# A change to a kernel

A Trainium2 kernel in raw Bass for eight cores. Each change is traced through the code before it is run; then its result is given, and at the end why.

## The inputs

From the reference program:

~~~python
kernel_name = 'mk_seq_preln_d2_jaxref_r8_b1bc8b'
~~~

The reference program's inputs, by name, type and shape, before any split over the cores:

~~~text
L0_attn_x: float32 [8, 256, 128]
L0_attn_Wqkv: float32 [128, 384]
L0_attn_Wproj: float32 [128, 128]
L0_attn_cascade_w: float32 [15]
L0_ffn_w1_w: float32 [512, 128]
L0_ffn_w1_s: float32 [512]
L0_ffn_w2_w: float32 [512, 128]
L0_ffn_w2_s: float32 [512]
L0_ffn_h1_w: float32 [512, 512]
L0_ffn_h1_s: float32 [512]
L0_ffn_h2_w: float32 [512, 512]
L0_ffn_h2_s: float32 [512]
L0_ffn_w3_w: float32 [128, 512]
L0_ffn_w3_s: float32 [128]
L1_attn_W_q: float32 [128, 128]
L1_attn_W_k: float32 [128, 128]
L1_attn_W_v: float32 [128, 128]
L1_attn_W_o: float32 [128, 128]
L1_attn_R: float32 [8, 16]
L1_ffn_gate_w: float32 [128, 8]
L1_ffn_gate_b: float32 [8]
L1_ffn_w1: float32 [8, 128, 512]
L1_ffn_w3: float32 [8, 128, 512]
L1_ffn_w2: float32 [8, 512, 128]
~~~

## The kernel

This version passes the check below. Parts that the changes do not touch are left out, as marked.

~~~python
from contextlib import ExitStack
import numpy as np
import concourse.bass as bass
from concourse import mybir
ALU = mybir.AluOpType
ACT = mybir.ActivationFunctionType
F32 = mybir.dt.float32
BF16 = mybir.dt.bfloat16
I32 = mybir.dt.int32
AX = mybir.AxisListType
P = 128
NCORES, T, D = 8, 256, 128
TB = T // P
BANK = 512
H, HD = 16, 8
# ... lines 16 to 21 left out
HG = 4
NG = H // HG
E = 8
# ... lines 25 to 43 left out
class LayerNorm:
# ... lines 45 to 47 left out
    def vector(self, dve):
# ... lines 49 to 60 left out
        nc.vector.tensor_scalar(twice, r.norm_moments[:, :, 1], EPS, 4.0, ALU.add, ALU.mult).then_inc(sems.var_ready, 1)
# ... lines 62 to 67 left out
        for tb in range(TB):
            nc.vector.tensor_scalar(root[:, tb:tb + 1], deviation[:, tb:tb + 1], inverse[:, tb:tb + 1], guess[:, tb:tb + 1],
                                    ALU.mult, ALU.add).then_inc(sems.refined, 1)
        for tb in range(TB):
            dve.wait_ge(sems.refined, TB * turn + tb + 1)
            nc.vector.tensor_scalar(r.xn[:, tb, :], self.rows[tb], r.norm_moments[:, tb, 0:1], root[:, tb:tb + 1],
                                    ALU.subtract, ALU.mult).then_inc(sems.normed, 1)
        dve.wait_ge(sems.turned, TB * turn + 2)
        nc.vector.tensor_copy(r.xnT[:, P:T], self.tp[:, 1, 0:P])
    def tensor(self, pe):
# ... lines 78 to 80 left out
        for tb in range(TB):
            pe.wait_ge(sems.normed, TB * turn + tb + 1)
            nc.tensor.transpose(self.tp[:, tb, 0:P], r.xn[:, tb, :], r.ident[:]).then_inc(sems.turned, 1)
# ... lines 84 to 121 left out
def mask_queries(nc, pool, r, first, last):
    pool.wait_ge(r.attn_w_loaded, 16 * 4)
    for h in range(first, last):
        nc.gpsimd.tensor_scalar(r.queries[:, h, :], r.qT[:], r.head_rows[:, h:h + 1], 1.0, ALU.mult,
                                ALU.mult).then_inc(r.masked, 1)
def project_rotated(nc, r):
    with ExitStack() as ctx:
        def sem(name):
            return ctx.enter_context(nc.semaphore(f"p0_{name}"))
# ... lines 131 to 135 left out
        projected, multiplied, rotated, values_ready = (sem(n) for n in ("projected", "multiplied", "rotated", "values_ready"))
# ... lines 137 to 150 left out
        def _(dve):
            dve.wait_ge(r.rot_loaded, 16)
            for s in range(2):
                dve.wait_ge(projected, s + 1)
                nc.vector.tensor_tensor(straight[:, s, :], pp[:, 2 * s, 0:T], r.rot[:, s, 0, :], ALU.mult).then_inc(multiplied, 1)
                nc.vector.tensor_tensor(crossed[:, s, :], pp[:, 2 * s + 1, 0:T], r.rot[:, s, 1, :],
                                        ALU.mult).then_inc(multiplied, 1)
                dve.wait_ge(multiplied, 2 * s + 2)
                nc.vector.tensor_tensor((r.qT, r.kT)[s][:], straight[:, s, :], crossed[:, s, :], ALU.add).then_inc(rotated, 1)
# ... lines 160 to 169 left out
def cascade_attention(nc, r, a):
    with ExitStack() as ctx:
        def sb(name, shape, dt=F32):
            return ctx.enter_context(nc.sbuf_tensor(f"ca_{name}", shape, dt))
        def sem(name):
            return ctx.enter_context(nc.semaphore(f"ca_{name}"))
# ... lines 176 to 187 left out
        attn = sb("attn", [P, TB, D])
        attnT = sb("attnT", [P, TB, P])
        ps = ctx.enter_context(nc.psum_tensor("ca_ps", [P, 2, BANK], F32))
# ... lines 191 to 194 left out
        (scored, scores_copied, bias_ready, maxed, exped, inverted, mixed, turned, probT_copied, weighed,
         all_inverted, normed, attn_turned, attnT_copied) = (sem(n) for n in (
# ... lines 197 to 218 left out
        def _(pe):
            def score(h):
# ... lines 221 to 223 left out
                for tb in range(TB):
# ... lines 225 to 227 left out
                    last = nc.tensor.matmul(ps[:, h % 2, mine], r.ident_b[:], r.causal[:], start=False, stop=True,
# ... lines 229 to 237 left out
            def turn(h):
# ... lines 239 to 241 left out
                for i in range(3):
                    last = nc.tensor.transpose(pt[:, h % 2, i * P:(i + 1) * P], prob[:, h % 2, i * P:(i + 1) * P], r.ident[:])
                last.then_inc(turned, 1)
            def weigh(h):
                pe.wait_ge(probT_copied, h + 1)
                own = slice(h * HD, (h + 1) * HD)
# ... lines 248 to 270 left out
            for tb in range(TB):
                nc.tensor.matmul(pf[:, tb, 0:D], r.ident[:], r.x[:, tb, :], start=True, stop=False)
            for tb in range(TB):
                pe.wait_ge(normed, tb + 1)
                nc.tensor.transpose(pt[:, tb, 0:P], attn[:, tb, :], r.ident[:]).then_inc(attn_turned, 1)
# ... lines 276 to 280 left out
        def _(act):
            def copy_scores(h):
                act.wait_ge(scored, h + 1)
                if h >= 2:
                    act.wait_ge(maxed, TB * (h - 1))
                nc.scalar.activation(scores[:, h % 2, :], ps[:, h % 2, 0:P + T], ACT.Copy, scale=-1.0).then_inc(scores_copied, 1)
            def exps(h):
                for n, tb in enumerate(ORDER):
                    act.wait_ge(maxed, TB * h + n + 1)
# ... lines 290 to 302 left out
        def _(dve):
            def peak(h):
# ... lines 305 to 307 left out
                for tb in ORDER:
                    if h:
                        nc.vector.tensor_tensor_reduce(biased[:, h % 2, AT[tb]], scores[:, h % 2, AT[tb]], pb[:, 0:KEYS[tb]],
                                                       op0=ALU.add, op1=ALU.min, scale=1.0, scalar=2 * BIG,
                                                       accum_out=nmax[:, h % 2, tb:tb + 1]).then_inc(maxed, 1)
                    else:
                        nc.vector.tensor_scalar(biased[:, 0, AT[tb]], scores[:, 0, AT[tb]], 0.0, None, ALU.add, ALU.min,
                                                accum_out=nmax[:, 0, tb:tb + 1]).then_inc(maxed, 1)
            def mixing(h):
                for n, tb in enumerate(ORDER):
# ... lines 318 to 320 left out
                    nc.vector.tensor_tensor(mix[:, h % 2, tb:tb + 1], rden[:, h % 2, tb:tb + 1], r.cascade_t[:, h:h + 1],
                                            ALU.mult).then_inc(mixed, 1)
# ... lines 323 to 338 left out
            for tb in range(TB):
                nc.vector.tensor_tensor(attn[:, tb, :].rearrange("p (h d) -> p h d", d=HD), po[:, tb, :, :],
                                        rall[:, tb, :].unsqueeze(2).broadcast_to((P, H, HD)), ALU.mult).then_inc(normed, 1)
# ... lines 342 to 345 left out
def feed_forward(nc, r):
    with ExitStack() as ctx:
        def sb(name, shape, dt=F32):
            return ctx.enter_context(nc.sbuf_tensor(f"ff_{name}", shape, dt))
        def sem(name):
            return ctx.enter_context(nc.semaphore(f"ff_{name}"))
# ... lines 352 to 356 left out
        up, gated, first, summed, gelued, out_ready = (sem(n) for n in "up gated first summed gelued out_ready".split())
# ... lines 358 to 360 left out
        def _(pe):
# ... lines 362 to 381 left out
            for k in range(HT):
                pe.wait_ge(gelued, HT + k + 1)
                for tb in range(TB):
                    last = nc.tensor.matmul(po[:, tb, 0:D], hid[:, 2, k, tb * P:(tb + 1) * P], r.w3T[:, k, :],
                                            start=(k == 0), stop=(k == HT - 1))
                    if k == HT - 1:
                        last.then_inc(out_ready, 1)
# ... lines 389 to 404 left out
        def _(dve):
            dve.wait_ge(r.ff_w_loaded, 16 * 10)
            for f in range(HT):
                dve.wait_ge(gated, f + 1)
                nc.vector.scalar_tensor_tensor(hid[:, 0, f, :], pu[:, f, T:2 * T], r.s2[:, f:f + 1], gate[:, f % 2, :],
                                               ALU.mult, ALU.mult).then_inc(first, 1)
            for tb in range(TB):
                dve.wait_ge(out_ready, tb + 1)
                nc.vector.tensor_tensor(r.x[:, tb, :], r.x[:, tb, :], po[:, tb, 0:D], ALU.add).then_inc(r.x_made, 1)
            norm.vector(dve)
def project_hashed(nc, r):
    with ExitStack() as ctx:
        def sem(name):
            return ctx.enter_context(nc.semaphore(f"p1_{name}"))
# ... lines 419 to 421 left out
        projected, q_ready, hashed, signed = (sem(n) for n in "projected q_ready hashed signed".split())
# ... lines 423 to 439 left out
        def _(dve):
# ... lines 441 to 446 left out
            for tb in range(TB):
                dve.wait_ge(signed, tb + 1)
                nc.vector.tensor_scalar(r.bits[:, tb, :, 1, :], r.bits[:, tb, :, 0, :], -1.0, 1.0, ALU.mult, ALU.add)
def clustered_attention(nc, r):
    with ExitStack() as ctx:
        def sb(name, shape, dt=F32):
            return ctx.enter_context(nc.sbuf_tensor(f"cl_{name}", shape, dt))
        def sem(name):
            return ctx.enter_context(nc.semaphore(f"cl_{name}"))
        def per_group(name):
            return [sem(f"{name}{g}") for g in range(NG)]
        rounds = ITERS + 1
        LAG = 2
        steps = [(n, n % NG) for n in range(rounds * NG)]
# ... lines 461 to 464 left out
        least = sb("least", [P, NG, TB * HG])
# ... lines 466 to 470 left out
        GIVEN = HG * (HD + 1)
        cent_own = sb("cent_own", [P, H * CP])
        cl_size = sb("cl_size", [P, NG])
        cl_rsize = sb("cl_rsize", [P, NG])
        scale = sb("scale", [P, NG])
        top_logit = sb("top_logit", [P, NG, 2])
        total = sb("total", [P, NG, 2])
        ex = sb("ex", [P, NG, T])
        work = sb("work", [P, NG, T])
        best = sb("best", [P, NG, TOP])
        mass = sb("mass", [P, NG])
        base = sb("base", [P, NG, T])
        baseT = sb("baseT", [P, NG, T])
        labelT_f = sb("labelT_f", [P, NG, T])
        given = sb("given", [P, NG, HG, HD + 1])
        peak = sb("peak", [P, NG, GP])
# ... lines 487 to 490 left out
        picked = sb("picked", [P, TB, HG, HD])
        attn = sb("attn", [P, TB, D])
        attnT = sb("attnT", [P, TB, P])
        ps = ctx.enter_context(nc.psum_tensor("cl_ps", [P, 2, BANK], F32))
        pst = ctx.enter_context(nc.psum_tensor("cl_pst", [P, 2, BANK], F32))
        pm = ctx.enter_context(nc.psum_tensor("cl_pm", [P, NG, T], BF16))
# ... lines 497 to 499 left out
        pbase = ctx.enter_context(nc.psum_tensor("cl_pbase", [P, BANK], F32))
        bits_at = (pm[:, :, 0:P], pw[:].rearrange("p b t -> p (b t)").bitcast(BF16).rearrange("p (g t) -> p g t", g=NG)[:, :, 0:P])
        pn = po_bank[:]
        pl = (ps[:, 1, 0:T], pst[:, 0, 0:T], pst[:, 1, 0:T], pw[:, 1, :])
        pd = (pbase[:, 0:T], pw[:, 0, :])
        tokens_at = slice(3 * P, 3 * P + NG)
        def group_labels(g, tb):
            return r.label[:, tb, g * HG:(g + 1) * HG, :].rearrange("p h c -> p (h c)")
        rest_at, given_at = (slice(T, T + HG * HD), slice(T + HG * HD, T + HG * HD + TB * GIVEN))
        (labelled, counted, filled_ready, moved, totalled, inverted, far, scaled, by_token, leasts, split_steps, stored, bits_turned,
         bits_copied, by_tokens, q1_ready, v_ready) = (sem(n) for n in (
             "labelled counted filled_ready moved totalled inverted far scaled by_token leasts split_steps stored bits_turned "
# ... lines 512 to 525 stand in the diff
        norm = LayerNorm(nc, r, 3, ps, po_bank[:], pst)
        @block.tensor
        def _(pe):
            def clear_counts():
                for b in range(2):
                    nc.tensor.matmul(ps[:, b, 0:2 * P], r.warm[:, 0:P], r.warm[:, 0:2 * P], start=True, stop=True)
            def count(n, g):
                if n >= NG:
                    pe.wait_ge(labelled, n - NG + 1)
                elif n >= 2:
                    pe.wait_ge(moved, n - 1)
                    pe.wait_ge(inverted, n - 1)
                for tb in range(TB):
                    for j in range(HG):
                        at = slice(j * CP, j * CP + C)
                        nc.tensor.matmul(ps[j * CP:(j + 1) * CP, n % 2, at],
                                         r.bits[:, tb, g * HG + j, :, :].rearrange("p e i -> p (e i)"), r.label[:, tb, g * HG + j, 0:C],
                                         start=(tb == 0), stop=(tb == TB - 1), skip_group_check=True)
                    for j in range(HG):
                        at = slice(P + j * CP, P + j * CP + C)
                        last = nc.tensor.matmul(ps[j * CP:(j + 1) * CP, n % 2, at], r.ones_b[:], r.label[:, tb, g * HG + j, 0:C],
                                                start=False, stop=(tb == TB - 1), skip_group_check=True)
                last.then_inc(counted, 1)
            def total(n, g):
                pe.wait_ge(moved, n + 1)
                nc.tensor.matmul(ps[:, n % 2, 2 * P:2 * P + 1], spread[:, g, :, :].rearrange("p j c -> p (j c)"), r.share_b[:],
# ... lines 552 to 555 left out
            def turn_distance(n):
# ... lines 557 to 559 left out
                for tb in range(TB):
                    last = nc.tensor.transpose(pst[:, n % 2, tb * P:(tb + 1) * P], far_rows[:, n % 2, tb * P:(tb + 1) * P], r.ident[:])
                last.then_inc(by_token, 1)
            def turn_bits():
                for tb in range(TB):
                    for g in range(NG):
# ... lines 566 to 583 left out
            def tally(g):
                for tb in range(TB):
                    last = nc.tensor.matmul(ps[:, 0, tokens_at][:, g:g + 1], group_labels(g, tb), r.ones_b[:, 0:1],
# ... lines 587 to 590 left out
                    last = nc.tensor.transpose(pm[:, g, tb * P:(tb + 1) * P], group_labels(g, tb), r.ident_b[:])
                last.then_inc(labels_turned, 1)
            def logits(g):
                pe.wait_ge(cent_ready, g + 1)
                if g == 0:
                    pe.wait_ge(inverted, len(steps))
                if g in (1, 2):
# ... lines 598 to 628 stand in the diff
                    last = nc.tensor.matmul(ps[:, h % 2, tb * T:(tb + 1) * T], r.qs[:, h, tb * P:(tb + 1) * P], r.ks[:, h, :],
                                            start=True, stop=True)
                last.then_inc(scored, 1)
            def turn_parts(g):
                pe.wait_ge(parts_ready, g + 1)
                if g:
# ... lines 635 to 638 left out
            def scoreT(h):
                if h in BY_VECTOR:
                    pe.wait_ge(rows_moved, BY_VECTOR.index(h) + 1)
                else:
                    pe.wait_ge(rows_ready, h + 1 - sum(b < h for b in BY_VECTOR))
                if h >= 2:
                    pe.wait_ge(exped, h - 1)
                for kb in range(TB):
                    last = nc.tensor.matmul(pst[:, h % 2, kb * T:(kb + 1) * T], r.ks[:, h, kb * P:(kb + 1) * P], r.qs[:, h, :],
                                            start=True, stop=True)
                last.then_inc(scoredT, 1)
# ... lines 650 to 658 left out
            def turn_out(g):
                pe.wait_ge(outT_copied, g + 1)
                if g:
                    pe.wait_ge(picked_ready, g)
                for tb in range(TB):
                    last = nc.tensor.transpose(po[:, tb, :, :].rearrange("p j c -> p (j c)"), outT[:, g % 2, tb * P:(tb + 1) * P],
                                               r.ident[:])
# ... lines 666 to 668 left out
            for n, g in steps:
# ... lines 670 to 672 left out
                if n >= 1:
                    total(*steps[n - 1])
# ... lines 675 to 687 left out
            total(*steps[-1])
# ... lines 689 to 699 left out
            for g in range(1, NG):
                pe.wait_ge(labelled, final + g + 1)
                sum_queries(g)
            for g in range(1, NG):
                tally(g)
            pe.wait_ge(labelT_copied, 1)
            for g in range(1, NG):
                turn_labels(g)
            logits(1)
            keep_warm(nc, r, pbase[:], 7)
# ... lines 710 to 712 left out
            turn_base(0)
# ... lines 714 to 722 left out
            scoreT(0)
            scoreT(1)
# ... lines 725 to 727 left out
            scoreT(2)
            value(0)
            score(7)
            scoreT(3)
            turn_parts(1)
            pe.wait_ge(softmaxed, NG)
# ... lines 734 to 736 left out
            scoreT(4)
            scoreT(5)
            score(8)
            give(0)
            score(9)
            scoreT(6)
            turn_base(1)
            scoreT(7)
# ... lines 745 to 750 left out
            value(1)
            scoreT(8)
            scoreT(9)
            score(14)
            score(15)
            give(1)
            scoreT(10)
            turn_out(1)
# ... lines 759 to 777 stand in the diff
            keep_warm(nc, r, pw[:].rearrange("p b t -> p (b t)"), 5)
            for tb in range(TB):
                pe.wait_ge(out_ready, NG)
                nc.tensor.transpose(ps[:, tb, 0:P], attn[:, tb, :], r.ident[:]).then_inc(featuresT, 1)
            for tb in range(TB):
                pe.wait_ge(features_copied, TB)
# ... lines 784 to 786 left out
        def _(act):
            def fill(n):
                act.wait_ge(counted, n + 1)
                nc.scalar.activation(filled[:, n % 2, :, :], ps[:, n % 2, P:2 * P].rearrange("p (j c) -> p j c", c=CP)[:, :, 0:C],
# ... lines 791 to 796 left out
            def softmax(g):
                act.wait_ge(scale_ready, 1 if g == 0 else 2)
                act.wait_ge(logit_maxed, g + 1)
                nc.scalar.activation(ex[:, g, :], pl[g], ACT.Exp, bias=top_logit[:, g, 1:2], scale=scale[:, g:g + 1],
                                     accum_out=total[:, g, 0:1]).then_inc(softmaxed, 1)
            def finish(g):
                act.wait_ge(total_inverted, g + 1)
                act.wait_ge(topped[g], 1)
                nc.scalar.activation(base[:, g, :], work[:, g, :], ACT.Relu, scale=total[:, g, 1:2]).then_inc(base_ready, 1)
            def copy_labels(first, last):
                act.wait_ge(labels_turned, last)
                nc.scalar.activation(labelT_f[:, first:last, :], pm[:, first:last, :], ACT.Copy).then_inc(labelT_copied, 1)
            def copy_base(g):
                act.wait_ge(base_turned, g + 1)
                nc.scalar.activation(baseT[:, g, :], pbase[:, 0:T], ACT.Copy).then_inc(base_copied, 1)
            def keep(g):
                act.wait_ge(gave, g + 1)
                dst = r.base_out[:, :, g * HG:(g + 1) * HG, :].rearrange("p t j d -> p t (j d)")
                nc.scalar.activation(dst, pbase[:, given_at].rearrange("p (t n) -> p t n", t=TB), ACT.Copy).then_inc(kept, 1)
# ... lines 816 to 820 left out
            def raise_bars(g, heads):
                act.wait_ge(topped[g], 1)
                for j in heads:
                    own = slice(j * CP, j * CP + C)
                    nc.scalar.activation(r.ks[own, g * HG + j, :], work[own, g, :], ACT.Copy, scale=-BIG, bias=-BIG).then_inc(bars, 1)
# ... lines 826 to 835 left out
            for n, g in steps:
# ... lines 837 to 844 left out
                if n == LAG + 2:
                    act.wait_ge(by_tokens, 2)
                    nc.scalar.activation(r.v32[:, :, :, 0:HD],
# ... lines 848 to 854 left out
            copy_labels(1, NG)
            softmax(1)
            raise_bars(0, (0, 1))
            finish(0)
            raise_bars(0, (2,))
            softmax(2)
            raise_bars(0, (3,))
            copy_base(0)
            copy_rows(0)
            copy_rows(1)
            raise_bars(1, (0, 1))
            exps(0)
            copy_rows(2)
            exps(1)
            copy_rows(3)
# ... lines 870 to 888 stand in the diff
            exps(8)
            exps(9)
            keep(1)
            exps(10)
# ... lines 893 to 909 stand in the diff
        @block.gpsimd
        def _(pool):
            def split_part(s, i):
                src = (r.q1T, r.k1T, r.q1)[s][:]
                to = [parts[:, s, m, :] if s < 2 else r.qtok[:, m, :, :].rearrange("p t d -> p (t d)") for m in range(3)]
                if i:
                    pool.wait_ge(split_steps, 4 * s + i)
                elif s == 2:
# ... lines 918 to 925 left out
                for i in range(4):
                    split_part(s, i)
            def place_labels(g):
                pool.wait_ge(labelT_copied, 1 if g == 0 else 2)
                for j in range(HG):
                    own = slice(j * CP, (j + 1) * CP)
# ... lines 932 to 954 stand in the diff
                sp.wait_ge(split_steps, 4 * (s + 1))
                sp.dma_start(r.parts_dram[s].rearrange("a p t -> p a t"), parts[:, s, :, :]).then_inc(stored, 16)
            sp.wait_ge(stored, 16 * 2)
            sp.wait_ge(r.stacks_cleared, 2)
            for s, (dst, slots) in enumerate(((r.qs, Q_SLOTS), (r.ks, K_SLOTS))):
                for i, part in enumerate(slots):
                    for j in range(HG):
                        at = QK_AT[j] + i * HD
                        sp.dma_start(dst[at:at + HD, j::HG, :], r.parts_dram[s, part].rearrange(
                            "(g j d) t -> j d g t", j=HG, d=HD)[j]).then_inc(r.stacks_loaded, 16)
        @block.vector
        def _(dve):
            def move(n, g):
                dve.wait_ge(filled_ready, n + 1)
                nc.vector.copy_predicated(spread[:, g, :, 0:C], filled[:, n % 2, :, :].bitcast(I32),
                                          ps[:, n % 2, 0:P].rearrange("p (j c) -> p j c", c=CP)[:, :, 0:C]).then_inc(moved, 1)
            def invert(n):
                dve.wait_ge(totalled, n + 1)
                nc.vector.reciprocal(rsize[:, n % 2:n % 2 + 1], ps[:, n % 2, 2 * P:2 * P + 1]).then_inc(inverted, 1)
# ... lines 974 to 984 left out
            def centroids(g):
                dve.wait_ge(summed, 1 if g == 0 else NG)
                own = slice(g * W, (g + 1) * W)
                nc.vector.tensor_tensor(cent_own[:, own], pn[:, own], r.head_mask[:, own], ALU.mult).then_inc(cent_ready, 1)
            def count_tokens(first, last):
                dve.wait_ge(tallied, last)
                nc.vector.tensor_scalar(cl_size[:, first:last], ps[:, 0, tokens_at][:, first:last], 1.0, None,
# ... lines 992 to 995 left out
            def scales(first, last):
                dve.wait_ge(size_inverted, 1 if first == 0 else 2)
                nc.vector.tensor_scalar(scale[:, first:last], cl_rsize[:, first:last], SCALE, None, ALU.mult).then_inc(scale_ready, 1)
# ... lines 999 to 1001 left out
            def scale_top(g):
                dve.wait_ge(peaked, g + 1)
                dve.wait_ge(scale_ready, 1 if g == 0 else 2)
                nc.vector.tensor_tensor(top_logit[:, g, 1:2], top_logit[:, g, 0:1], scale[:, g:g + 1],
                                        ALU.mult).then_inc(logit_maxed, 1)
            def invert_total(g):
                dve.wait_ge(softmaxed, g + 1)
                nc.vector.reciprocal(total[:, g, 1:2], total[:, g, 0:1]).then_inc(total_inverted, 1)
            def largest(g, i):
# ... lines 1011 to 1014 left out
                nc.vector.max(best[:, g, i * 8:(i + 1) * 8], (work if i else ex)[:, g, :]).then_inc(taken[g], 1)
            def take_out(g, i):
                dve.wait_ge(taken[g], 2 * i + 1)
                nc.vector.match_replace(work[:, g, :], best[:, g, i * 8:(i + 1) * 8], (work if i else ex)[:, g, :], -1.0).then_inc(
                    topped[g] if i == ROUNDS - 1 else taken[g], 1)
            def take(g, n):
                (largest, take_out)[n % 2](g, n // 2)
# ... lines 1022 to 1035 stand in the diff
                dve.wait_ge(scored, h + 1)
                nc.vector.tensor_reduce(peak[:, g, j * TB:(j + 1) * TB], ps[:, h % 2, :].rearrange("p (b t) -> p b t", b=TB), AX.X, ALU.max,
                                        negate=True).then_inc(maxed, 1)
            def first_part(g):
                dve.wait_ge(maxed, (g + 1) * HG)
                nc.vector.tensor_copy(r.label[:, :, g * HG:(g + 1) * HG, C].rearrange("p t j -> p j t"),
                                      peak[:, g, :].rearrange("p (j t) -> p j t", t=TB)).then_inc(peak_split, 1)
# ... lines 1043 to 1046 left out
                                        ALU.subtract).then_inc(parts_ready, 1)
            def move_rows(h):
                g, j = h // HG, h % HG
                dve.wait_ge(turned, g + 1)
                own = slice(j * CP, (j + 1) * CP)
                nc.vector.tensor_copy(r.qs[own, h, :], pm[own, 0, :]).then_inc(rows_moved, 1)
            def invert_den(g):
# ... lines 1054 to 1075 stand in the diff
                if n >= LAG:
                    nearest(*steps[n - LAG])
                invert(n)
                if n >= LAG:
                    label(*steps[n - LAG])
            before_last, last = steps[-LAG:]
            centroids(0)
# ... lines 1083 to 1092 left out
            invert_total(0)
            take(0, 1)
            count_tokens(1, NG)
            take(0, 2)
            centroids(1)
            invert_sizes(1, NG)
            take(0, 3)
            scales(1, NG)
# ... lines 1101 to 1116 left out
            peaks(3)
            take(1, 4)
            first_part(0)
            take(1, 5)
            second_part(0)
            take(1, 6)
            centroids(3)
# ... lines 1124 to 1130 stand in the diff
            take(2, 1)
            peaks(5)
            scale_top(3)
            peaks(6)
            take(2, 2)
            peaks(7)
            take(2, 3)
            first_part(1)
            take(2, 4)
            second_part(1)
            take(2, 5)
            take(3, 0)
            take(2, 6)
            take(3, 1)
            take(2, 7)
# ... lines 1146 to 1162 stand in the diff
            first_part(2)
            factors(0)
# ... lines 1165 to 1190 stand in the diff
def mixture(nc, r, out_dram):
    with ExitStack() as ctx:
        def sb(name, shape, dt=F32):
            return ctx.enter_context(nc.sbuf_tensor(f"me_{name}", shape, dt))
        def sem(name):
            return ctx.enter_context(nc.semaphore(f"me_{name}"))
        DEEP = 5
        LAG = 4
# ... lines 1199 to 1204 left out
        picked = sb("picked", [P, TB, E])
# ... lines 1206 to 1213 left out
        logits_ready, step, exped, up, gated, mult, used, added = (
            sem(n) for n in "logits_ready step exped up gated mult used added".split())
        block = ctx.enter_context(nc.Block())
        top, total, rtotal, pair, rpair = (small[:, i, :] for i in range(5))
        units = [(e, f) for e in range(E) for f in range(HT)]
        @block.tensor
        def _(pe):
            def up_project(u):
                e, f = units[u]
                if u >= DEEP:
                    pe.wait_ge(mult, u - DEEP + 1)
# ... lines 1225 to 1227 left out
            def down(u):
                e, f = units[u]
                pe.wait_ge(mult, u + 1)
# ... lines 1231 to 1249 left out
        def _(act):
            for u in range(len(units)):
                act.wait_ge(up, u + 1)
                if u >= DEEP:
                    act.wait_ge(mult, u - DEEP + 1)
# ... lines 1255 to 1259 left out
        def _(dve):
            def wide(s):
                return s.unsqueeze(2).broadcast_to((P, TB, E))
            def multiply(u):
# ... lines 1264 to 1266 left out
                nc.vector.tensor_tensor(hid[:, u % DEEP, :], pu[:, u % DEEP, T:2 * T], gate[:, u % DEEP, :], ALU.mult).then_inc(mult, 1)
            def add_expert(e):
# ... lines 1269 to 1271 left out
                for tb in range(TB):
                    nc.vector.scalar_tensor_tensor(r.x[:, tb, :], po[:, e % 2, tb * D:(tb + 1) * D], comb[:, tb, e:e + 1],
                                                   r.x[:, tb, :], ALU.mult, ALU.add).then_inc(added, 1)
            def shift_logits():
                dve.wait_ge(logits_ready, 1)
                nc.vector.tensor_tensor(logit[:], pr[:, 0:TB * E].rearrange("p (n e) -> p n e", e=E),
                                        r.gate_b[:].unsqueeze(1).broadcast_to((P, TB, E)), ALU.add).then_inc(step, 1)
# ... lines 1279 to 1284 left out
            def softmax_logits():
                dve.wait_ge(exped, 1)
                nc.vector.tensor_reduce(total, prob[:, :, 0:E], AX.X, ALU.add).then_inc(step, 1)
                dve.wait_ge(step, 6)
                nc.vector.reciprocal(rtotal, total).then_inc(step, 1)
                dve.wait_ge(step, 7)
                nc.vector.tensor_tensor(prob[:, :, 0:E], prob[:, :, 0:E], wide(rtotal), ALU.mult).then_inc(step, 1)
# ... lines 1292 to 1300 left out
            def weights():
                dve.wait_ge(step, 13)
                nc.vector.tensor_tensor(picked[:], rest[:, :, 0:E], prob[:, :, 0:E], ALU.not_equal).then_inc(step, 1)
                nc.vector.tensor_tensor(pair, best[:, :, 0], best[:, :, 1], ALU.add).then_inc(step, 1)
# ... lines 1305 to 1307 left out
                nc.vector.tensor_tensor(share[:], prob[:, :, 0:E], wide(rpair), ALU.mult).then_inc(step, 1)
                dve.wait_ge(step, 17)
                nc.vector.tensor_tensor(comb[:], share[:], picked[:], ALU.mult).then_inc(step, 1)
# ... lines 1311 to 1313 left out
            for u in range(len(units)):
# ... lines 1315 to 1317 left out
                done = u - LAG
                if done >= HT and done % HT == 0:
                    if done == HT:
                        dve.wait_ge(step, 18)
                    add_expert(done // HT - 1)
# ... lines 1323 to 1330 left out
ARRAYS = ["x", "L0_attn_Wqkv", "L0_attn_Wproj", "L0_attn_cascade_w", "w1T", "w1_scale", "w2T", "w2_scale",
          "h1T", "h1_scale", "h2T", "h2_scale", "w3T", "L0_ffn_w3_s", "L1_attn_W_q", "L1_attn_W_k", "L1_attn_W_v",
          "L1_attn_W_o", "L1_attn_R", "L1_ffn_gate_w", "L1_ffn_gate_b", "L1_ffn_w1", "L1_ffn_w3", "L1_ffn_w2",
          "ident", "ident_b", "causal", "rot", "first_labels", "tie_rows", "head_mask", "pair_mask",
          "head_rows"]
def load_first(sp, r, a):
    sp.dma_start(r.x[:], a["x"].rearrange("(t p) d -> p t d", p=P)).then_inc(r.x_loaded, 16)
    sp.dma_start(r.wqkv0[:], a["L0_attn_Wqkv"]).then_inc(r.wqkv0_loaded, 16)
    sp.dma_start(r.ident[:], a["ident"]).then_inc(r.ident_loaded, 16)
    sp.dma_start(r.rot[:], a["rot"]).then_inc(r.rot_loaded, 16)
    sp.dma_start(r.cascade[:], a["L0_attn_cascade_w"].unsqueeze(0).broadcast_to((P, H - 1))).then_inc(r.cascade_loaded, 16)
    for dst, name in ((r.head_rows, "head_rows"), (r.ident_b, "ident_b"), (r.causal, "causal"), (r.wo0, "L0_attn_Wproj")):
        sp.dma_start(dst[:], a[name]).then_inc(r.attn_w_loaded, 16)
def load_rest(sp, r, a):
    for dst, name in ((r.w1T, "w1T"), (r.w2T, "w2T"), (r.s1, "w1_scale"), (r.s2, "w2_scale"), (r.sh1, "h1_scale"),
                      (r.sh2, "h2_scale")):
        sp.dma_start(dst[:], a[name]).then_inc(r.ff_w_loaded, 16)
    for dst, name in ((r.h1T, "h1T"), (r.h2T, "h2T"), (r.w3T, "w3T")):
        sp.dma_start(dst[:], a[name].rearrange("(k p) o -> p k o", p=P)).then_inc(r.ff_w_loaded, 16)
# ... lines 1350 to 1354 left out
    for h in range(H):
        sp.dma_start(r.hash_rows[h * HD:(h + 1) * HD, h * BITS:(h + 1) * BITS], a["L1_attn_R"]).then_inc(r.hash_loaded, 16)
    for dst, name in ((r.label, "first_labels"), (r.ties, "tie_rows"),
                      (r.head_mask, "head_mask"), (r.pair_mask, "pair_mask")):
        sp.dma_start(dst[:], a[name]).then_inc(r.masks_loaded, 16)
    for dst, name in ((r.e_w1, "L1_ffn_w1"), (r.e_w3, "L1_ffn_w3")):
        sp.dma_start(dst[:], a[name].rearrange("e p f -> p e f")).then_inc(r.moe_w_loaded, 16)
# ... lines 1362 to 1364 left out
def turn_rotary_weights(nc, pool, r):
    pool.wait_ge(r.wqkv0_loaded, 16)
    for odd in range(2):
        for s in range(2):
            src = r.wqkv0[:, s * D:(s + 1) * D].rearrange("p (h i e) -> p h i e", i=HD // 2, e=2)[:, :, :, odd]
            dst = r.wrot[:, odd, s, :].rearrange("p (h a i) -> p h a i", a=2, i=HD // 2)
            nc.gpsimd.tensor_copy(dst, src.unsqueeze(2).broadcast_to((P, H, 2, HD // 2))).then_inc(r.rotary_weights, 1)
def program(nc, a, out):
    with ExitStack() as ctx:
        def sb(name, shape, dt=F32):
            return ctx.enter_context(nc.sbuf_tensor(name, shape, dt))
        r = Resident()
        r.x, r.xn, r.xnT = sb("x", [P, TB, D]), sb("xn", [P, TB, D]), sb("xnT", [P, T])
        r.ident, r.ident_b, r.causal = sb("ident", [P, P]), sb("ident_b", [P, P], BF16), sb("causal", [P, P], BF16)
# ... lines 1379 to 1396 left out
        r.bits, r.bitsT = sb("bits", [P, TB, H, 2, BITS], BF16), sb("bitsT", [P, NG, T], BF16)
        r.label = sb("label", [P, TB, H, CP], BF16)
        r.ties, r.ones_b, r.share_b = sb("ties", [P, 1]), sb("ones_b", [P, CP], BF16), sb("share_b", [P, 1], BF16)
        r.spread = sb("spread", [P, NG, HG, CP], BF16)
        r.head_mask, r.pair_mask = sb("head_mask", [P, H * CP]), sb("pair_mask", [P, HG, HD + 1])
        r.base_out = sb("base_out", [P, TB, H, HD + 1])
# ... lines 1403 to 1407 left out
        def sem(name):
            return ctx.enter_context(nc.semaphore(name))
        r.x_loaded, r.ident_loaded, r.masks_loaded = sem("x_loaded"), sem("ident_loaded"), sem("masks_loaded")
        r.wqkv0_loaded, r.rot_loaded, r.cascade_loaded = sem("wqkv0_loaded"), sem("rot_loaded"), sem("cascade_loaded")
        r.attn_w_loaded, r.ff_w_loaded, r.attn1_w_loaded = sem("attn_w_loaded"), sem("ff_w_loaded"), sem("attn1_w_loaded")
        r.hash_loaded, r.moe_w_loaded = sem("hash_loaded"), sem("moe_w_loaded")
        r.out_stored, r.warm_ready = sem("out_stored"), sem("warm_ready")
        r.x_made, r.norm_sems = sem("x_made"), NormSemaphores()
        (r.norm_sems.stats_ready, r.norm_sems.aggregated, r.norm_sems.var_ready, r.norm_sems.rooted, r.norm_sems.inverted, r.norm_sems.guessed, r.norm_sems.refined,
         r.norm_sems.normed, r.norm_sems.turned) = (
             sem(f"norm_{n}") for n in "stats_ready aggregated var_ready rooted inverted guessed refined normed turned".split())
        r.masked = sem("masked")
        r.consts_ready, r.rotary_weights, r.stacks_loaded = sem("consts_ready"), sem("rotary_weights"), sem("stacks_loaded")
        r.stacks_cleared = sem("stacks_cleared")
# ... lines 1422 to 1428 left out
def shape_constants():
    f, bf = np.float32, mybir.dt.np(BF16)
    k = {}
    k["ident"] = np.eye(P, dtype=f)
# ... lines 1433 to 1435 left out
    inv = (f(1) / np.power(f(10000), np.arange(0, HD, 2, dtype=f) / f(HD))).astype(f)
    rot = np.zeros((P, 2, 2, T), f)
    for h in range(H):
        ang = np.outer(np.arange(T, dtype=f), inv * f(10000.0 ** (h / H))).T
        cos, sin = np.cos(ang), np.sin(ang)
        rows = slice(h * HD, (h + 1) * HD)
# ... lines 1442 to 1452 left out
    k["head_rows"] = (np.arange(P)[:, None] // HD == np.arange(H)[None, :]).astype(f)
    k["head_mask"] = np.repeat(k["head_rows"], CP, axis=1)
    k["pair_mask"] = own[:, :, None].astype(f) * np.ones((1, 1, HD + 1), f)
    return k
def kernel(**inputs):
    import concourse.bacc as bacc
    from concourse.bass_utils import run_bass_kernel_spmd
    given = {n: np.ascontiguousarray(v) for n, v in inputs.items()}
    for short in ("w1", "w2", "h1", "h2", "w3"):
        given[short + "T"] = np.ascontiguousarray(given[f"L0_ffn_{short}_w"].T)
    for short in ("w1", "w2", "h1", "h2"):
        given[short + "_scale"] = np.ascontiguousarray(given[f"L0_ffn_{short}_s"].reshape(HT, P).T)
    given.update(shape_constants())
    sequences = given.pop("L0_attn_x")
    given["x"] = sequences[0]
    nc = bacc.Bacc("TRN2", target_bir_lowering=False, num_devices=1)
    args = {n: nc.dram_tensor(f"in_{n}", given[n].shape, mybir.dt.from_np(given[n].dtype), kind="ExternalInput").ap()
# ... lines 1470 to 1472 left out
    shared = {f"in_{n}": given[n] for n in ARRAYS if n != "x"}
# ... lines 1474 to 1476 left out
~~~

## The check

Each version is built for the chip and then run in the instruction-level simulator with its race detector on. The run must end, and the outputs must be finite and agree with the reference within bounds. A version can fail by a data race, a semaphore race, a deadlock, NaN or inf, wrong values, a read of memory that it has not written, or a refusal by the build. The simulator fills memory that was never written with NaN and refuses most reads of bytes that still belong to an earlier tile.

## Change 1, to the kernel above

~~~diff
--- before.py
+++ after.py
@@ -512,14 +512,16 @@
              "bits_copied by_tokens q1_ready v_ready").split())
         (tallied, summed, cl_sized, size_inverted, scale_ready, cent_ready, labels_turned, labelT_copied, logits_ready, peaked,
          logit_maxed, softmaxed, total_inverted, base_ready, base_turned, base_copied, valued, masked, gave, kept, own_labels,
-         bars, far_bars, rows_moved) = (sem(n) for n in (
+         bars, far_bars, rows_moved, base_made, base_moved, rest_kept) = (sem(n) for n in (
              "tallied summed cl_sized size_inverted scale_ready cent_ready labels_turned labelT_copied logits_ready peaked "
              "logit_maxed softmaxed total_inverted base_ready base_turned base_copied valued masked gave kept own_labels "
-             "bars far_bars rows_moved").split())
+             "bars far_bars rows_moved base_made base_moved rest_kept").split())
         (scored, maxed, peak_split, parts_ready, turned, rows_ready, scoredT, exped, weighed, outT_copied, out_turned,
          den_inverted, factored, picked_ready, out_ready, featuresT, features_copied) = (sem(n) for n in (
              "scored maxed peak_split parts_ready turned rows_ready scoredT exped weighed outT_copied out_turned "
              "den_inverted factored picked_ready out_ready featuresT features_copied").split())
+        turned_base = [pbase] * (NG - 1) + [ps[:, 0, :]]
+        rest_bank = [pbase] * (NG - 1) + [ps[:, 1, :]]
         taken, topped, massed, mass_given = (per_group(n) for n in ("taken", "topped", "massed", "mass_given"))
         final = len(steps) - NG
         block = ctx.enter_context(nc.Block())
@@ -598,31 +600,39 @@
                     pe.wait_ge(labelled, len(steps) - 2 + g)
                 nc.tensor.matmul(pl[g], cent_own[:, g * W:(g + 1) * W], r.k1T[:], start=True, stop=True).then_inc(logits_ready, 1)
             def turn_base(g):
-                pe.wait_ge(base_ready, g + 1)
-                if g:
+                if g == 0:
+                    pe.wait_ge(base_ready, 1)
+                else:
+                    pe.wait_ge(base_made, g)
+                if g == NG - 1:
+                    pe.wait_ge(maxed, H)
+                elif g:
                     pe.wait_ge(kept, g)
                 for t in range(TB):
-                    last = nc.tensor.transpose(pbase[:, t * P:(t + 1) * P], base[:, g, t * P:(t + 1) * P], r.ident[:])
+                    last = nc.tensor.transpose(turned_base[g][:, t * P:(t + 1) * P], base[:, g, t * P:(t + 1) * P], r.ident[:])
                 last.then_inc(base_turned, 1)
             def value(g):
-                pe.wait_ge(base_copied, g + 1)
+                if g < 2:
+                    pe.wait_ge(base_copied, g + 1)
+                else:
+                    pe.wait_ge(base_moved, g - 1)
                 for t in range(TB):
-                    last = nc.tensor.matmul(pbase[:, rest_at].rearrange("p (j d) -> p j d", d=HD), baseT[:, g, t * P:(t + 1) * P],
+                    last = nc.tensor.matmul(rest_bank[g][:, rest_at].rearrange("p (j d) -> p j d", d=HD), baseT[:, g, t * P:(t + 1) * P],
                                             r.v32[:, t, g * HG:(g + 1) * HG, 0:HD], start=(t == 0), stop=(t == TB - 1))
                 last.then_inc(valued, 1)
             def give(g):
                 pe.wait_ge(masked, g + 1)
                 pe.wait_ge(mass_given[g], 1)
                 for t in range(TB):
-                    last = nc.tensor.matmul(pbase[:, given_at][:, t * GIVEN:(t + 1) * GIVEN], labelT_f[:, g, t * P:(t + 1) * P],
+                    last = nc.tensor.matmul(rest_bank[g][:, given_at][:, t * GIVEN:(t + 1) * GIVEN], labelT_f[:, g, t * P:(t + 1) * P],
                                             given[:, g, :, :].rearrange("p j d -> p (j d)"), start=True, stop=True)
                 last.then_inc(gave, 1)
             def score(h):
                 pe.wait_ge(own_labels, h + 1)
-                if h >= HG and h % HG >= 2:
-                    pe.wait_ge(far_bars, 2 * (h // HG - 1) + h % HG - 1)
+                if h < HG + 2:
+                    pe.wait_ge(bars, h + 1)
                 else:
-                    pe.wait_ge(bars, h + 1 if h < HG else 2 * (h // HG) + h % HG + 3)
+                    pe.wait_ge(far_bars, h - HG - 1)
                 if h >= 2:
                     pe.wait_ge(maxed, h - 1)
                 for tb in range(TB):
@@ -759,19 +769,19 @@
             scoreT(11)
             turn_parts(3)
             turn_base(2)
+            turn_base(3)
             weigh(2, (0, 1, 2, 3))
             scoreT(12)
             value(2)
             scoreT(13)
+            value(3)
+            scoreT(14)
             give(2)
-            scoreT(14)
-            turn_base(3)
+            give(3)
             turn_out(2)
             scoreT(15)
-            value(3)
             weigh(3, (0, 1))
             weigh(3, (2, 3))
-            give(3)
             for tb in range(TB):
                 nc.tensor.matmul(pst[:, tb, 0:D], r.ident[:], r.x[:, tb, :], start=True, stop=False)
             turn_out(NG - 1)
@@ -870,19 +880,15 @@
             exps(2)
             softmax(3)
             exps(3)
-            finish(1)
             for h in range(4, 8):
                 copy_rows(h)
             copy_out(0)
-            raise_bars(2, (0, 1))
             exps(4)
             exps(5)
             keep(0)
             exps(6)
             exps(7)
-            finish(2)
             copy_base(1)
-            raise_bars(3, (0, 1))
             copy_out(1)
             for h in range(8, 12):
                 copy_rows(h)
@@ -893,17 +899,12 @@
             exps(11)
             copy_rows(12)
             copy_rows(14)
-            copy_base(2)
-            finish(3)
             exps(12)
             copy_out(2)
             exps(13)
-            keep(2)
             exps(14)
-            copy_base(3)
             exps(15)
             copy_out(3)
-            keep(3)
             act.wait_ge(featuresT, 1)
             nc.scalar.activation(attnT[:, 0, :], ps[:, 0, 0:P], ACT.Copy).then_inc(features_copied, 1)
             norm.scalar(act)
@@ -932,23 +933,57 @@
                     if g or j:
                         pool.wait_ge(own_labels, g * HG + j)
                     if j == 0 and g >= 2:
-                        pool.wait_ge(far_bars, 2 * (g - 1))
+                        pool.wait_ge(far_bars, 4 * (g - 2) + 2)
+                    if j == 0 and g == 3:
+                        pool.wait_ge(base_made, 2)
                     nc.gpsimd.tensor_copy(r.qs[own, g * HG + j, :], labelT_f[own, g, :]).then_inc(own_labels, 1)
             def raise_far_bars(g):
                 pool.wait_ge(topped[g], 1)
                 pool.wait_ge(own_labels, min(NG, g + 1) * HG)
-                for j in (2, 3):
+                if g == 2:
+                    pool.wait_ge(mass_given[0], 1)
+                for j in ((2, 3) if g == 1 else range(HG)):
                     own = slice(j * CP, j * CP + C)
-                    if g > 1 or j > 2:
-                        pool.wait_ge(far_bars, 2 * (g - 1) + j - 2)
+                    done = j - 2 if g == 1 else 2 + 4 * (g - 2) + j
+                    if done:
+                        pool.wait_ge(far_bars, done)
                     nc.gpsimd.tensor_scalar(r.ks[own, g * HG + j, :], work[own, g, :], -BIG, -BIG, ALU.mult, ALU.add).then_inc(far_bars, 1)
+            def make_base(g):
+                if g == 1:
+                    pool.wait_ge(own_labels, 3 * HG)
+                elif g == 3:
+                    pool.wait_ge(far_bars, 2 + 2 * HG)
+                pool.wait_ge(topped[g], 1)
+                pool.wait_ge(total_inverted, g + 1)
+                nc.gpsimd.tensor_scalar(base[:, g, :], work[:, g, :], total[:, g, 1:2], 0.0, ALU.mult, ALU.max).then_inc(base_made, 1)
+            def give_mass(g):
+                if g == 1:
+                    pool.wait_ge(far_bars, 2 + HG)
+                pool.wait_ge(massed[g], 1)
+                pool.wait_ge(total_inverted, g + 1)
+                nc.gpsimd.tensor_scalar(given[:, g, :, HD], r.pair_mask[:, :, HD], mass[:, g:g + 1], total[:, g, 1:2],
+                                        ALU.mult, ALU.mult).then_inc(mass_given[g], 1)
+            def add_rest(g):
+                pool.wait_ge(picked_ready, g + 1)
+                nc.gpsimd.tensor_tensor(attn[:, :, g * HG * HD:(g + 1) * HG * HD].rearrange("p t (j d) -> p t j d", d=HD),
+                                        picked[:], r.base_out[:, :, g * HG:(g + 1) * HG, 0:HD], ALU.add).then_inc(out_ready, 1)
             place_labels(0)
             place_labels(1)
             raise_far_bars(1)
             place_labels(2)
+            make_base(1)
+            give_mass(0)
             raise_far_bars(2)
+            give_mass(1)
+            make_base(2)
             place_labels(3)
             raise_far_bars(3)
+            make_base(3)
+            give_mass(2)
+            give_mass(3)
+            add_rest(0)
+            add_rest(1)
+            add_rest(2)
         @block.sync
         def _(sp):
             for s in range(2):
@@ -1022,14 +1057,16 @@
             def sum_mass(g):
                 dve.wait_ge(taken[g], 2 * ROUNDS - 1)
                 nc.vector.tensor_reduce(mass[:, g:g + 1], best[:, g, :], AX.X, ALU.add).then_inc(massed[g], 1)
-            def give_mass(g):
-                dve.wait_ge(massed[g], 1)
-                dve.wait_ge(total_inverted, g + 1)
-                nc.vector.tensor_scalar(given[:, g, :, HD], r.pair_mask[:, :, HD], mass[:, g:g + 1], total[:, g, 1:2],
-                                        ALU.mult, ALU.mult).then_inc(mass_given[g], 1)
+            def move_base(g):
+                dve.wait_ge(base_turned, g + 1)
+                nc.vector.tensor_copy(baseT[:, g, :], turned_base[g][:, 0:T]).then_inc(base_moved, 1)
+            def keep_rest(g):
+                dve.wait_ge(gave, g + 1)
+                dst = r.base_out[:, :, g * HG:(g + 1) * HG, :].rearrange("p t j d -> p t (j d)")
+                nc.vector.tensor_copy(dst, rest_bank[g][:, given_at].rearrange("p (t n) -> p t n", t=TB)).then_inc(rest_kept, 1)
             def mask(g):
                 dve.wait_ge(valued, g + 1)
-                nc.vector.tensor_tensor(given[:, g, :, 0:HD], pbase[:, rest_at].rearrange("p (j d) -> p j d", d=HD),
+                nc.vector.tensor_tensor(given[:, g, :, 0:HD], rest_bank[g][:, rest_at].rearrange("p (j d) -> p j d", d=HD),
                                         r.pair_mask[:, :, 0:HD], ALU.mult).then_inc(masked, 1)
             def peaks(h):
                 g, j = h // HG, h % HG
@@ -1054,22 +1091,22 @@
                 dve.wait_ge(out_turned, g + 1)
                 nc.vector.reciprocal(rden[:], po[:, :, :, HD]).then_inc(den_inverted, 1)
             def factors(g):
-                dve.wait_ge(kept, g + 1)
+                if g < 2:
+                    dve.wait_ge(kept, g + 1)
+                else:
+                    dve.wait_ge(rest_kept, g - 1)
                 dve.wait_ge(den_inverted, g + 1)
                 nc.vector.tensor_tensor(factor[:], rden[:], r.base_out[:, :, g * HG:(g + 1) * HG, HD], ALU.mult).then_inc(factored, 1)
             def exact_part(g):
                 dve.wait_ge(factored, g + 1)
+                if g:
+                    dve.wait_ge(out_ready, g)
                 nc.vector.tensor_tensor(picked[:], po[:, :, :, 0:HD], factor[:].unsqueeze(3).broadcast_to((P, TB, HG, HD)),
                                         ALU.mult).then_inc(picked_ready, 1)
             def add_rest(g):
                 dve.wait_ge(picked_ready, g + 1)
                 nc.vector.tensor_tensor(attn[:, :, g * HG * HD:(g + 1) * HG * HD].rearrange("p t (j d) -> p t j d", d=HD),
                                         picked[:], r.base_out[:, :, g * HG:(g + 1) * HG, 0:HD], ALU.add).then_inc(out_ready, 1)
-            def combine(g):
-                invert_den(g)
-                factors(g)
-                exact_part(g)
-                add_rest(g)
             dve.wait_ge(r.masks_loaded, 16 * 4)
             for n, g in steps:
                 move(n, g)
@@ -1124,7 +1161,6 @@
             take(1, 7)
             sum_mass(0)
             invert_total(1)
-            give_mass(0)
             take(2, 0)
             top(3)
             peaks(4)
@@ -1146,17 +1182,17 @@
             take(3, 2)
             sum_mass(1)
             take(3, 3)
-            give_mass(1)
             mask(0)
             take(3, 4)
             invert_total(2)
             take(3, 5)
             sum_mass(2)
             take(3, 6)
-            give_mass(2)
             peaks(8)
             take(3, 7)
+            invert_total(3)
             peaks(9)
+            sum_mass(3)
             peaks(10)
             invert_den(0)
             peaks(11)
@@ -1165,26 +1201,30 @@
             second_part(2)
             exact_part(0)
             peaks(12)
-            add_rest(0)
             peaks(13)
             mask(1)
             peaks(14)
-            invert_total(3)
             peaks(15)
-            sum_mass(3)
             first_part(3)
-            give_mass(3)
             second_part(3)
             move_rows(13)
+            move_base(2)
+            move_rows(15)
+            move_base(3)
             invert_den(1)
-            move_rows(15)
+            mask(2)
             factors(1)
+            mask(3)
             exact_part(1)
-            add_rest(1)
-            mask(2)
-            combine(2)
-            mask(3)
-            combine(3)
+            keep_rest(2)
+            keep_rest(3)
+            invert_den(2)
+            factors(2)
+            exact_part(2)
+            invert_den(3)
+            factors(3)
+            exact_part(3)
+            add_rest(3)
             dve.wait_ge(featuresT, 2)
             nc.vector.tensor_copy(attnT[:, 1, :], ps[:, 1, 0:P]).then_inc(features_copied, 1)
             norm.vector(dve)
~~~

### Trace

1. Hunks in order.
   - New semaphores `base_made`, `base_moved`, `rest_kept`. Lists `turned_base` and `rest_bank` send group 3 to `ps[:, 0, :]` and `ps[:, 1, :]`, and groups 0 to 2 to `pbase`.
   - PE: new waits in `turn_base` and `value`, new banks in `value` and `give`, new bar counts in `score`.
   - PE order: `turn_base(3)`, `value(3)`, `give(3)` move earlier.
   - ACT: `finish(1..3)`, `raise_bars(2/3)`, `copy_base(2/3)`, `keep(2/3)` are removed.
   - Pool: far bars cover all heads of groups 2 and 3; `make_base`, `give_mass`, `add_rest(0..2)` are added.
   - DVE: `move_base`, `keep_rest`, new waits in `factors` and `exact_part`, and a new tail order.

2. Bars. ACT now raises `(0,1)`, `(2,)`, `(3,)` of group 0 and `(0,1)` of group 1, so `bars` reaches 6. `score` waits `bars, h + 1` for h=0..5, at most 6. For h=6 it waits `far_bars` 1, for h=8 it waits 3, for h=15 it waits 10. Pool: g=1 gives `done` 0,1; g=2 gives 2..5; g=3 gives 6..9; the total is 10. The third increment belongs to head 8 and the tenth to head 15. `place_labels(2)` waits 2 and `place_labels(3)` waits 6, both issued already. The counts match.

3. Could Pool increments of one semaphore be reordered? The Trainium skill's GPSIMD page says cores run ahead of each other between Pool instructions. The partial-partition instructions (`own`) touch different cores, and each waits for its predecessor: `own_labels, g * HG + j` and `far_bars, done`. Changes from partial to full width also wait: `own_labels` 12 before `make_base(1)`, `far_bars` 6 before `give_mass(1)`, 10 before `make_base(3)`. Full to partial: `mass_given[0]` before `raise_far_bars(2)`, `base_made` 2 before `place_labels(3)`. Unguarded neighbours such as `make_base(1)`/`give_mass(0)` and `give_mass(1)`/`make_base(2)` are both 128 partitions wide, so each core finishes them in order and so do their completions. `base_made` 1 therefore precedes 2. No data crosses partitions.

4. Pool operands. `make_base` reads `work`, `total` and an immediate 0.0 and writes `base`: all SBUF. `ALU.mult, ALU.max` with 0 equals the removed Relu with scale. Taken entries are -1 and become 0 because the scale is positive. `give_mass` and `add_rest` also stay in SBUF. `topped[g]`, `total_inverted, g + 1` and `massed[g]` order the reads; `pair_mask` is covered because DVE waited `masks_loaded` before its increments. Pool writes column HD of `given`, DVE columns 0:HD, so the bytes are disjoint, and `give` waits both.

5. Does Pool's in-order stream block PE early? PE issues `score(8)` before `give(0)`. Head 8 needs `far_bars` 3, behind `make_base(1)` (`topped[1]`, `total_inverted` 2) and `give_mass(0)`, and it needs `topped[2]`. DVE reaches `take(1,7)`, `sum_mass(0)`, `invert_total(1)`, then `take(2,7)`, and of the peaks needs only those up to 7. Scores 6 and 7 need `far_bars` 1 and 2, raised before `make_base(1)`. No cycle is formed.

6. Middle section. `peaks(12)` needs `place_labels(3)`, behind `give_mass(1)` and `make_base(2)`. Their producers `sum_mass(1)` and `invert_total(2)` come before `peaks(8)` on DVE. `raise_far_bars(3)` needs `topped[3]` from `take(3,7)`, which comes before `peaks(12)`. `invert_total(3)` now stands before `peaks(9)` and needs `softmaxed` 4. PE itself waits `softmaxed, NG` before `score(8)`, so that is already met when `peaks(8)` passes. `give(0)` needs `mask(0)`, and `keep(0)` then lets `turn_base(1)` pass before `scoreT(7)`; ACT issues `keep(0)` before `exps(6)`.

7. `turn_base(3)` waits `maxed, H` = 16. Scores 14 and 15 were issued before `give(1)`, and `turn_parts(3)` just before already waits `parts_ready` 4, which DVE gives after `peaks(15)`. DVE needs `mask(1)` between `peaks(13)` and `peaks(14)`; `value(1)` is on PE earlier. `base_made` 3 depends only on Pool work that is satisfied.

8. PSUM contents and banks. `turn_base(2)` writes `pbase[0:256]` after `kept` 2. `move_base(2)` reads it, and `value(2)` waits `base_moved` 1. `mask(2)` precedes `give(2)` through `masked` 3. `keep_rest(2)` follows `gave` 3, and no PE write to `pbase` comes later. Group 3: transposes go to ps bank 0 after the last `peaks`. `value(3)` goes to bank 1 at columns 256:288 after `base_moved` 2, `give(3)` to 288:360, below 512. Its `start=True` clears bits in bank 1 only, where no group is open. The later `transpose(ps[:, tb, 0:P], ...)` waits `out_ready` 4, which follows `keep_rest(3)` on DVE through the `rest_kept` wait. No pair of engines overlaps on a bank.

9. DVE tail against PE. PE: `turn_base(2)`, `turn_base(3)`, `weigh(2)`, `scoreT(12)`, `value(2)`, `scoreT(13)`, `value(3)`, `scoreT(14)`, `give(2)`, `give(3)`, `turn_out(2)`. DVE: `move_rows(13)`, `move_base(2)`, `move_rows(15)`, `move_base(3)` need only `turned` 4 and `base_turned` 3 and 4. `invert_den(1)` needs `turn_out(1)`, issued earlier. `mask(2)` and `mask(3)` need `valued` 3 and 4, available before any give. `exact_part(1)` needs `out_ready` 1 from Pool `add_rest(0)`, behind `give_mass(3)`; `sum_mass(3)` and `invert_total(3)` are long issued. `turn_out(2)` needs `picked_ready` 2, from `exact_part(1)`, before the two `keep_rest` calls. `scoreT(14)` needs `exped` 13; ACT no longer has copies between. No circular wait appears; the inner waits of `exps` and `weigh` are left out.

10. `picked` is single-buffered and Pool now reads it. Could DVE overwrite it? `exact_part(g)` waits `out_ready, g`: g=1 waits 1, g=2 waits 2, g=3 waits 3, each the completed Pool add. `turn_out(3)` waits `picked_ready` 3 before overwriting `po`. `factor` and `rden` stay on DVE; `exact_part(2)` waits `factored` 3 before `invert_den(3)` rewrites `rden`, and `factors(3)` waits `den_inverted` 4, from the `invert_den(3)` issued after `exact_part(2)`.

11. `out_ready` has two incrementing engines. DVE adds the fourth only after `exact_part(3)` waited 3, so each threshold has one meaning. `base_out` for groups 0 and 1 comes from ACT and is ordered into Pool by `kept` in `factors` and then `picked_ready`. Group 2 comes through `rest_kept` 1, group 3 through `rest_kept` 2 on DVE before `add_rest(3)`.

12. Weighing. The riskiest new access is Pool reading `picked` while DVE moves on; `dve.wait_ge(out_ready, g)` closes it. Next is group 3 in the `ps` banks, closed by `pe.wait_ge(maxed, H)` and `base_moved`. Doubt remains over how the detector treats adjacent full-width Pool increments and over the left-out waits. The forecast is that it passes.

Verdict before the run: it passes the check (chance of passing: 82 in 100).

### Result

The version passed the check. It also gave the right result on a Trainium2 chip.

## Why change 1 passed

A near version failed with a data race:

~~~text
RaceCondition: Serialization hazard (Pool instruction with Q7 core 0 reading SBUF partitions 96-111 then Pool instruction with Q7 core 6 reading SBUF partitions 96-111): the earlier instruction is Pool instruction #63 and engine Pool is only synchronized with Pool instructions through #62 when the current instruction issues; two Q7 cores both reading, or both writing, the same 16 SBUF partitions at the same time can corrupt data and hang the Pool engine (seen on trn2 hardware). Make the Pool engine wait for the earlier instruction's completion before it issues the current one.
Earlier instruction:
[cut]
~~~

From that version to this one:

~~~diff
--- before.py
+++ after.py
@@ -935,8 +935,12 @@
                     if j == 0 and g >= 2:
                         pool.wait_ge(far_bars, 4 * (g - 2) + 2)
+                    if j == 0 and g == 3:
+                        pool.wait_ge(base_made, 2)
                     nc.gpsimd.tensor_copy(r.qs[own, g * HG + j, :], labelT_f[own, g, :]).then_inc(own_labels, 1)
             def raise_far_bars(g):
                 pool.wait_ge(topped[g], 1)
                 pool.wait_ge(own_labels, min(NG, g + 1) * HG)
+                if g == 2:
+                    pool.wait_ge(mass_given[0], 1)
                 for j in ((2, 3) if g == 1 else range(HG)):
                     own = slice(j * CP, j * CP + C)
@@ -946,8 +950,14 @@
                     nc.gpsimd.tensor_scalar(r.ks[own, g * HG + j, :], work[own, g, :], -BIG, -BIG, ALU.mult, ALU.add).then_inc(far_bars, 1)
             def make_base(g):
+                if g == 1:
+                    pool.wait_ge(own_labels, 3 * HG)
+                elif g == 3:
+                    pool.wait_ge(far_bars, 2 + 2 * HG)
                 pool.wait_ge(topped[g], 1)
                 pool.wait_ge(total_inverted, g + 1)
                 nc.gpsimd.tensor_scalar(base[:, g, :], work[:, g, :], total[:, g, 1:2], 0.0, ALU.mult, ALU.max).then_inc(base_made, 1)
             def give_mass(g):
+                if g == 1:
+                    pool.wait_ge(far_bars, 2 + HG)
                 pool.wait_ge(massed[g], 1)
                 pool.wait_ge(total_inverted, g + 1)
~~~

The change puts full-width Pool instructions (`make_base`, `give_mass`) between ones on slices of at most 32 partitions. In a Pool compute instruction the Q7 cores are counted from the start partition of the operand: a slice starting at partition 96 has core 0 on 96-111, while a full-width read has core 6 there. The Pool queue does not hold the second back; the Trainium skill's GPSIMD page says consecutive Pool instructions are no barrier between cores. The rule against two cores on the same 16 partitions comes from the message.

Between a full-width instruction and a slice at 32, 64 or 96, in either order, Pool must therefore know the earlier one complete, by a completion wait or an explicit drain. Partial to full: `pool.wait_ge(own_labels, 3 * HG)` (12) before `make_base(1)`, `far_bars` 6 before `give_mass(1)`, 10 before `make_base(3)`. Full to partial: `mass_given[0]` before `raise_far_bars(2)`, `base_made` 2 before `place_labels(3)`. There the first slice also starts at partition 0 and keeps the full-width core map, but the slices at 32, 64 and 96 do not; each of these also waits for the slice before it. Adjacent full-width ones share a core map, so each core takes them in order.

The near version lacks exactly these five waits. Its message, a slice read by core 0 and then core 6 on 96-111, fits a head `j` = 3 instruction followed by a full-width one. The pair is cut; three places fit, and the first, `place_labels(2)` then `make_base(1)`, is likely.

The trace in hindsight. The forecast was right. Step 3 decided it: it lists all five waits, with 12, 6, 10, `mass_given[0]` and `base_made` 2 correct, but its account is partly wrong. It says the slice instructions "touch different cores"; counted from the start partition, every slice begins again on core 0, and the 32-partition slices of `place_labels` all run on cores 0 and 1. It framed the danger as reordered increments, whereas the near run reports two cores reading the same partitions. Its waits cover that hazard all the same. The pass settles the doubt about adjacent full-width Pool instructions in the detector. Step 9 also says that ACT "no longer has copies between", but `copy_rows(12)` and `copy_rows(14)` still stand before `exps(12)`, and `copy_out(2)` before `exps(13)`; only `copy_base(2)`, `finish(3)`, `keep(2)` and the later ones are gone. The inner waits of `exps` and `weigh` in step 9 were left out, and the run shows no hang there.

To carry over. When full-width Pool instructions are inserted among ones starting at other partitions, check at every passage between a slice and full width, and between slices with different starts, for a Pool wait on the earlier instruction's completion, even where neither instruction reads what the other wrote.
